# Decoder layer: self-attention, cross-attention, gated MLP and retrieved expert rows

A Trainium2 kernel in raw Bass, and a series of changes to it. Each change is traced through the code, then its result is given.

For each of eight batches the kernel projects and rotates queries and keys, runs 32 causal self-attention units and eight cross-attention units, then a gated MLP in 16 chunks and a sum of expert rows fetched in 128 gathers. PE does the matmuls and transposes into the PSUM tensors `S`, `T`, `O` and `M`, while ACT does exponentials and PSUM copies, DVE reductions, norms and expert steps, and Pool gathers rows and stores results. SP streams weight pieces through a six-slot `ring`, and a slot is reloaded only after a semaphore count shows that its last matmul is done. Expert steps of units 8 to 15 are deferred into the next batch, spread over the places of `PLACES`, and ACT and DVE walk the same step numbers there. Counting semaphores order all engines, and `at(b, per_batch, k)` gives the count awaited in batch b.

## The inputs

The reference program's inputs, by name, type and shape:

~~~text
x: float32 [8, 512, 512]
ctx_1024: float32 [8, 120, 512]
L0_attn_Wq: float32 [512, 512]
L0_attn_Wk: float32 [512, 512]
L0_attn_Wv: float32 [512, 512]
L0_attn_Wo: float32 [512, 512]
L0_attn_bo: float32 [512]
L0_xattn_Wq: float32 [512, 512]
L0_xattn_bq: float32 [512]
L0_xattn_Wk: float32 [512, 512]
L0_xattn_bk: float32 [512]
L0_xattn_Wv: float32 [512, 512]
L0_xattn_bv: float32 [512]
L0_xattn_Wo: float32 [512, 512]
L0_xattn_bo: float32 [512]
L0_ffn_Wq: float32 [512, 512]
L0_ffn_keys: float32 [4, 128, 2, 64]
L0_ffn_down_embed: float32 [8192, 512]
L0_ffn_up_embed: float32 [8192, 512]
L0_ffn_Wg: float32 [2048, 512]
L0_ffn_Wu: float32 [2048, 512]
L0_ffn_Wd: float32 [512, 2048]
~~~

## The kernel

This version passes the check below. Parts that the changes do not touch are left out, as marked.

~~~python
from contextlib import ExitStack
import numpy as np
import concourse.bass as bass
from concourse import mybir
from concourse.alu_op_type import AluOpType as ALU
F32 = mybir.dt.float32
F16 = mybir.dt.float16
BF16 = mybir.dt.bfloat16
I32 = mybir.dt.int32
U32 = mybir.dt.uint32
ACT = mybir.ActivationFunctionType
AX = mybir.AxisListType
P = 128
B = 8
N = 512
D = 512
TT = N // P
CC = D // P
H = 16
HD = D // H
LKV = 120
EPS = 1e-5
SELF_SCALE = 1.0 / HD
CROSS_SCALE = float(HD) ** -0.5
CAUSAL_ADD = -10000.0
HUGE = 2.0 ** 60
PAIRS = H // 2
SELF_UNITS = TT * PAIRS
CROSS_UNITS = TT * 2
UNITS = SELF_UNITS + CROSS_UNITS
EH = 4
KEYS = 128
TOPK = 8
EXPERTS = 8192
SEL = EH * TOPK
EROW = 2 * D
LAST = EXPERTS - 1
INTER = 2048
CHUNKS = INTER // P
PIECE = 1024
RING = 6
W_Q, W_K, W_V, W_O, W_K2, W_V2, W_Q2, W_O2, W_FQ = range(0, 18, 2)
W_MLP = 18
PIECES = W_MLP + 3 * (CHUNKS // 2)
assert PIECES % RING == 0
LAPS = PIECES // RING
SLOTS = 16
GATHERS = TT * SEL
EUNITS = TT * EH
STEPS = 2 * TOPK + 2
AHEAD = 2
NOW_UNITS = 8
NOW_STEPS = NOW_UNITS * STEPS
NOW = NOW_UNITS * TOPK
MLP_STEPS = [12] * 2 + [13] * 8 + [10, 6]
assert len(MLP_STEPS) == CHUNKS - TT and sum(MLP_STEPS) == NOW_STEPS
ROTATIONS = 2 * CC
PLACES = ([9]
          + [3] * ROTATIONS + [2]
          + [0, 2, 2, 2, 2, 2, 0, 0]
          + [1, 0, 1, 5, 0, 0, 1, 1]
          + [1, 1, 2, 5, 1, 1, 2, 2]
          + [2, 2, 3, 6, 1, 1, 3, 3]
          + [10, 12, 14]
          + [1, 1, 1, 1, 6, 1, 6, 1])
START, FIRST_ROTATION = 0, 1
BESIDE_V = FIRST_ROTATION + ROTATIONS
FIRST_SELF = BESIDE_V + 1
BESIDE_OUT = FIRST_SELF + SELF_UNITS
BESIDE_NORM, BESIDE_Q2 = BESIDE_OUT + 1, BESIDE_OUT + 2
FIRST_CROSS = BESIDE_Q2 + 1
assert len(PLACES) == FIRST_CROSS + CROSS_UNITS and sum(PLACES) == (EUNITS - NOW_UNITS) * STEPS
assert PLACES[START] <= TOPK + 1
SELF_END = SELF_UNITS + 6
def deferred_steps(place):
    first = NOW_STEPS + sum(PLACES[:place])
    return range(first, first + PLACES[place])
def cross_tile(i):
    return (i + 1) % TT
def mlp_steps(k):
    first = sum(MLP_STEPS[:k - TT])
    return range(first, first + MLP_STEPS[k - TT])
def rows_left(steps):
    unit, s = divmod(steps, STEPS)
    return unit * TOPK + max(0, s - TOPK - 2) // 2 * 2
def deferred_rows(place):
    before = NOW_STEPS + sum(PLACES[:place])
    after = before + PLACES[place]
    return range(min(GATHERS, rows_left(before) + SLOTS), min(GATHERS, rows_left(after) + SLOTS))
def at(b, per_batch, k):
    return b * per_batch + k
def earlier(b):
    return not (isinstance(b, int) and b == 0)
def decoder_layer(nc, x_tok, x_feat, ctx_feat, pieces, keys, table, rows, cols, consts, out, NB=B):
    with ExitStack() as ctx:
        def sb(name, shape, dt=F32):
            return ctx.enter_context(nc.sbuf_tensor(name, shape, dt))
        def ps(name, shape):
            return ctx.enter_context(nc.psum_tensor(name, shape, F32))
        def sem(name):
            return ctx.enter_context(nc.semaphore(name))
# ... lines 102 to 175 left out
        invalid = glast
        glsum = sb("glsum", [P, TT])
        S = [ps("S0", [P, 2, 512]), ps("S1", [P, 2, 512])]
        T = ps("T", [P, 2, 512])
        O = ps("O", [P, 512])
        M = ps("M", [P, 512])
        accs = [S[0][:, 0], S[0][:, 1], S[1][:, 0], S[1][:, 1]]
        gu_banks = [(T[:, 0], T[:, 1]), (O[:, :], M[:, :])]
        rot_banks = [O[:, :], M[:, :]]
        v_bank = lambda t: T[:, 0] if t == 0 else M[:, :]
        fq_banks = [T[:, 0], T[:, 1], O[:, :], M[:, :]]
        spread_bank = lambda n: M[:, :] if n < 2 * TT - 1 else accs[3]
        EARLY, LATE = slice(0, N - P), slice(N - P, N)
        CROSS_EARLY, CROSS_LATE = slice(P, N), slice(0, P)
        const_in, const_ready, rows_clear = sem("const_in"), sem("const_ready"), sem("rows_clear")
        w_in = [sem(f"w_in{i}") for i in range(RING)]
        x_in, xT_in, ctx_in = sem("x_in"), sem("xT_in"), sem("ctx_in")
        row_in = [sem(f"row_in{i}") for i in range(SLOTS)]
        out_done = [sem(f"out_done{i}") for i in range(TT)]
# ... lines 195 to 211 left out
        NCONST = 15
        @block.sync
        def _(sp):
            for dst, src in ((identf[:, :], consts[:, 0:128]), (rotate[:, :], consts[:, 128:256]),
# ... lines 216 to 224 left out
                             (bcols[:, 0, :], cols[:, 0:CC]), (bcols[:, 1, :], cols[:, CC:2 * CC])):
                sp.dma_start(dst, src).then_inc(const_in, 16)
            def load(k):
                sp.dma_start(ring[:, k % RING, :], pieces[k]).then_inc(w_in[k % RING], 16)
            def batch(b):
                if earlier(b):
                    sp.wait_ge(proj_done, at(b, 12, 0))
                sp.dma_start(xT[:, :, :], x_feat[b]).then_inc(xT_in, 16)
                if earlier(b):
                    sp.wait_ge(y_ready, at(b, 8, 0))
                sp.dma_start(xres[:, :, :], x_tok[b]).then_inc(x_in, 16)
                if earlier(b):
                    sp.wait_ge(kv2_done, at(b, 2, 0))
                sp.dma_start(ctxT[:, :, :], ctx_feat[b]).then_inc(ctx_in, 16)
                for k in range(RING):
                    if earlier(b) and k % 3 < 2:
                        sp.wait_ge(gu_done, at(b, CHUNKS, 2 * (k // 3) - 2))
                    if earlier(b) and k % 3 == 2:
                        sp.wait_ge(down_done, at(b, CHUNKS, 2 * (k // 3) - 2))
                    load(k)
                for h in range(4):
                    sp.wait_ge(proj_done, at(b, 12, 2 * h + 2))
                    load(W_O + h)
                sp.wait_ge(proj_done, at(b, 12, 12))
                load(W_V2)
                load(W_V2 + 1)
                sp.wait_ge(oproj_done, at(b, 8, TT))
                load(W_Q2)
                load(W_Q2 + 1)
                sp.wait_ge(kv2_done, at(b, 2, 2))
                for k in range(W_O2, W_MLP):
                    load(k)
                for h in range(2):
                    sp.wait_ge(q2_done, at(b, CC, 2 * h + 2))
                    load(W_MLP + h)
                sp.wait_ge(oproj_done, at(b, 8, 8))
                load(W_MLP + 2)
                load(W_MLP + 3)
                for h in range(2):
                    sp.wait_ge(qf_done, at(b, CC, 2 * h + 2))
                    load(W_MLP + 4 + h)
                for g in range(2, CHUNKS // 2):
                    sp.wait_ge(gu_done, at(b, CHUNKS, 2 * g - 2))
                    load(W_MLP + 3 * g)
                    load(W_MLP + 3 * g + 1)
                    sp.wait_ge(down_done, at(b, CHUNKS, 2 * g - 2))
                    load(W_MLP + 3 * g + 2)
            batch(0)
            with sp.Fori(1, NB) as b:
                batch(b)
            for t in range(TT):
                sp.wait_ge(out_done[t], 16 * NB)
        @block.tensor
        def _(pe):
            mm = nc.tensor.matmul
            def weights(b, k):
                pe.wait_ge(w_in[k % RING], at(b, 16 * LAPS, 16 * (k // RING + 1)))
                return ring[:, k % RING, :].rearrange("p (c f) -> p c f", c=CC)
            def by_feature(b, dst, piece, j, rhs):
                w = weights(b, piece + j // 2)
                for c in range(CC):
                    last = mm(dst, lhsT=w[:, c, (j % 2) * P:(j % 2 + 1) * P], rhs=rhs[:, c, :],
                              start=(c == 0), stop=(c == CC - 1))
                return last
            def by_token_half(b, dst, piece, lhs, h):
                w = weights(b, piece + h)
                for c in range(CC):
                    last = mm(dst[:, h * 256:(h + 1) * 256], lhsT=lhs[:, c, :], rhs=w[:, c, :],
                              start=(c == 0), stop=(c == CC - 1))
                return last
            def by_token(b, dst, piece, lhs):
                by_token_half(b, dst, piece, lhs, 0)
                return by_token_half(b, dst, piece, lhs, 1)
            def project_qk(b, i):
                if i == 0:
                    pe.wait_ge(xT_in, at(b, 16, 16))
                if i < 2:
                    if earlier(b):
                        pe.wait_ge(hid_ready, at(b, CHUNKS, -1))
                else:
                    pe.wait_ge(qk0_ready, at(b, 8, i - 1))
                by_feature(b, T[:, i % 2], W_Q if i < 4 else W_K, i % 4, xT).then_inc(proj_done, 1)
            def rotate_qk(b, i):
                pe.wait_ge(qk0_ready, at(b, 8, i + 1))
                if i < 2:
                    if earlier(b):
                        pe.wait_ge(hid_ready, at(b, CHUNKS, 0))
                else:
                    pe.wait_ge(rot_used, at(b, 8, i - 1))
                mm(rot_banks[i % 2], lhsT=rotate[:, :], rhs=qk0[:, i % 2, :], start=True, stop=True).then_inc(rot_done, 1)
            def project_v(b, t, h):
                if t == 0 and h == 0:
                    pe.wait_ge(qk0_ready, at(b, 8, 7))
                if t >= 2 and h == 0:
                    pe.wait_ge(v_ready, at(b, TT, t))
                last = by_token_half(b, v_bank(t), W_V, xT[:, :, t * P:(t + 1) * P], h)
                if h == 1:
                    last.then_inc(proj_done, 1)
            def self_scores(b, u):
                t, p = divmod(u, PAIRS)
                width = (t + 1) * P
                if u == 0:
                    pe.wait_ge(rope_ready, at(b, 8, 8))
                    if earlier(b):
                        pe.wait_ge(acc_taken, at(b, TT, 0))
                if u >= 2:
                    pe.wait_ge(p_ready, at(b, UNITS, u - 1))
                for hh in range(2):
                    r = 64 * (p % 2) + 32 * hh
                    q = qT[r:r + 32, p // 2, t * P:width]
                    if t > 0:
                        mm(S[u % 2][:, hh, 0:t * P], lhsT=q, rhs=kT[r:r + 32, p // 2, 0:t * P], start=True, stop=True)
                    mm(S[u % 2][:, hh, t * P:width], lhsT=q, rhs=kT[r:r + 32, p // 2, t * P:width], start=True, stop=False)
                for hh in range(2):
                    last = mm(S[u % 2][:, hh, t * P:width], lhsT=identh[:, :], rhs=maskh[:, :], start=False, stop=True)
                last.then_inc(s_done, 1)
            def self_turn(b, u):
                t = u // PAIRS
                pe.wait_ge(p_ready, at(b, UNITS, u + 1))
                for hh in range(2):
                    if u == 0:
                        pe.wait_ge(v_ready, at(b, TT, 1))
                    else:
                        pe.wait_ge(pt_ready, at(b, 2 * UNITS, 2 * (u - 1) + hh + 1))
                    for k in range(t + 1):
                        last = nc.tensor.transpose(T[:, hh, k * P:(k + 1) * P], prob[:, u % 2, hh, k * P:(k + 1) * P],
                                                   identf[:, :])
                    last.then_inc(t_done, 1)
            def self_values(b, u):
                t, p = divmod(u, PAIRS)
                if p == 0:
                    pe.wait_ge(v_ready, at(b, TT, t + 1))
                if p == 0 and t > 0:
                    pe.wait_ge(attn_ready, at(b, 8, t))
                pe.wait_ge(pt_ready, at(b, 2 * UNITS, 2 * u + 2))
                for k in range(t + 1):
                    for hh in range(2):
                        h = 2 * p + hh
                        r = 64 * (p % 2) + 32 * hh
                        last = mm(O[r:r + HD, (p // 2) * P:(p // 2 + 1) * P], lhsT=vtok[:, k, h * HD:(h + 1) * HD],
                                  rhs=pT[:, u % 2, hh, k * P:(k + 1) * P], start=(k == 0), stop=(k == t))
                last.then_inc(pv_done, 1)
            def spread_sums(b, n):
                pe.wait_ge(rinv_ready, at(b, 8, n + 1))
                if n == 0:
                    pe.wait_ge(v_ready, at(b, TT, TT))
                if 0 < n <= TT:
                    pe.wait_ge(xt_ready, at(b, 8, n))
# ... lines 373 to 378 left out
            def project_out(b, n):
                pe.wait_ge(attn_ready, at(b, 8, n + 1))
                if n == 2 * TT - 1:
                    pe.wait_ge(y_ready, at(b, 8, n))
                by_token(b, M[:, :], W_O if n < TT else W_O2, attnT).then_inc(oproj_done, 1)
            def turn_norm(b, n):
                pe.wait_ge(xn_ready, at(b, 8, n + 1))
                src = xres[:, n, :] if n < TT else x2[:, cross_tile(n - TT), :]
                dst = M[:, :] if n < TT else accs[n - TT]
                for c in range(CC):
                    last = nc.tensor.transpose(dst[:, c * P:(c + 1) * P], src[:, c * P:(c + 1) * P], identf[:, :])
                last.then_inc(xt_done, 1)
            def project_k2(b):
                pe.wait_ge(ctx_in, at(b, 16, 16))
                pe.wait_ge(pt_ready, at(b, 2 * UNITS, 2 * SELF_UNITS - 1))
                for j in range(CC):
                    last = by_feature(b, T[:, 0, j * LKV:(j + 1) * LKV], W_K2, j, ctxT)
                last.then_inc(kv2_done, 1)
            def project_v2(b, h):
                if h == 0:
                    pe.wait_ge(pt_ready, at(b, 2 * UNITS, 2 * SELF_UNITS))
                last = by_token_half(b, T[0:LKV, 1], W_V2, ctxT, h)
                if h == 1:
                    last.then_inc(kv2_done, 1)
            def by_feature_split(b, dst, piece, j, rhs, columns):
                w = weights(b, piece + j // 2)
                for c in range(CC):
                    last = mm(dst[:, columns], lhsT=w[:, c, (j % 2) * P:(j % 2 + 1) * P], rhs=rhs[:, c, columns],
                              start=(c == 0), stop=(c == CC - 1))
                return last
            def project_q2_early(b, j):
                if j == 0:
                    pe.wait_ge(xt_ready, at(b, 8, TT - 1))
                if j == 2:
                    pe.wait_ge(p_ready, at(b, UNITS, SELF_UNITS))
                by_feature_split(b, accs[j], W_Q2, j, actT, EARLY)
            def project_q2_late(b, j):
                if j == 0:
                    pe.wait_ge(xt_ready, at(b, 8, TT))
                by_feature_split(b, accs[j], W_Q2, j, actT, LATE).then_inc(q2_done, 1)
            def cross_scores(b, v):
                t, g = cross_tile(v // 2), v % 2
                if v == 0:
                    pe.wait_ge(q2_ready, at(b, CC, CC))
                    pe.wait_ge(k2_ready, at(b, 1, 1))
                if v >= 2:
                    pe.wait_ge(p_ready, at(b, UNITS, SELF_UNITS + v - 1))
                for c in range(CC):
                    for hh in range(2):
                        r = 64 * g + 32 * hh
                        last = mm(S[v % 2][:, hh, c * LKV:(c + 1) * LKV], lhsT=qT[r:r + 32, c, t * P:(t + 1) * P],
                                  rhs=k2T[r:r + 32, c, :], start=True, stop=(t > 0))
                        if t == 0:
                            last = mm(S[v % 2][:, hh, c * LKV:(c + 1) * LKV], lhsT=identb[:, :], rhs=maskb[:, :],
                                      start=False, stop=True)
                last.then_inc(s_done, 1)
            def cross_turn(b, v):
                u = SELF_UNITS + v
                pe.wait_ge(p_ready, at(b, UNITS, u + 1))
                for hh in range(2):
                    if v == 0:
                        pe.wait_ge(k2_ready if hh == 0 else v2_ready, at(b, 1, 1))
                    else:
                        pe.wait_ge(pt_ready, at(b, 2 * UNITS, 2 * (u - 1) + hh + 1))
# ... lines 443 to 446 left out
            def cross_values(b, v):
                g = v % 2
                u = SELF_UNITS + v
                if g == 0:
                    pe.wait_ge(attn_ready, at(b, 8, TT + v // 2))
                for hh in range(2):
                    pe.wait_ge(pt_ready, at(b, 2 * UNITS, 2 * u + hh + 1))
                    r = 64 * g + 32 * hh
                    for c in range(CC):
                        h = 4 * c + 2 * g + hh
                        last = mm(O[r:r + HD, c * P:(c + 1) * P], lhsT=v2[0:LKV, h * HD:(h + 1) * HD],
                                  rhs=pT[0:LKV, v % 2, hh, c * P:(c + 1) * P], start=True, stop=True)
                last.then_inc(pv_done, 1)
            def project_fq_early(b, j):
                if j == 0:
                    pe.wait_ge(xt_ready, at(b, 8, 8 - 1))
                if j == 3:
                    pe.wait_ge(y_ready, at(b, 8, 8))
                by_feature_split(b, fq_banks[j], W_FQ, j, actT, CROSS_EARLY)
            def project_fq_late(b, j):
                if j == 0:
                    pe.wait_ge(xt_ready, at(b, 8, 8))
                by_feature_split(b, fq_banks[j], W_FQ, j, actT, CROSS_LATE).then_inc(qf_done, 1)
            def similarities(b, t):
                if t == 0:
# ... lines 472 to 498 left out
            def batch(b):
                for i in range(8):
                    project_qk(b, i)
                    if i == 1 and earlier(b):
                        down(b - 1, CHUNKS - 1)
                    if i >= 1:
                        rotate_qk(b, i - 1)
                for h in range(2):
                    project_v(b, 0, h)
                rotate_qk(b, 7)
                for u in range(SELF_END):
                    tile, stage = divmod(u - PAIRS, PAIRS)
                    if u < SELF_UNITS:
                        self_scores(b, u)
                    if 1 <= u < 2 * TT - 1:
                        project_v(b, (u + 1) // 2, (u + 1) % 2)
                    if u == SELF_UNITS:
                        self_values(b, u - 2)
                    if 1 <= u <= SELF_UNITS:
                        self_turn(b, u - 1)
                    if stage == 1 and tile >= 0:
                        spread_sums(b, tile)
                    if 2 <= u <= SELF_UNITS + 1 and u != SELF_UNITS:
                        self_values(b, u - 2)
                    if u == SELF_UNITS + 2:
                        project_k2(b)
                    if stage == 3 and tile >= 0:
                        project_out(b, tile)
                    if stage == 6 and tile >= 0:
                        turn_norm(b, tile)
                for j in range(CC):
                    project_q2_early(b, j)
                turn_norm(b, TT - 1)
                project_v2(b, 0)
                for j in range(CC):
                    project_q2_late(b, j)
                project_v2(b, 1)
                for v in range(CROSS_UNITS + 3):
                    if v < CROSS_UNITS:
                        cross_scores(b, v)
                    if v == CROSS_UNITS:
                        cross_values(b, v - 2)
                    if 1 <= v <= CROSS_UNITS:
                        cross_turn(b, v - 1)
                    if v >= 3 and v % 2 == 1:
                        spread_sums(b, TT + v // 2 - 1)
                    if 2 <= v <= CROSS_UNITS + 1 and v != CROSS_UNITS:
                        cross_values(b, v - 2)
                    if v >= 4 and v % 2 == 0:
                        project_out(b, TT + v // 2 - 2)
# ... lines 549 to 567 left out
        def _(act):
            def copy(dst, src, bias=0.0, scale=1.0):
                return nc.scalar.activation(dst, src, ACT.Identity, bias=bias, scale=scale)
            def expert_silu(b, q):
                t, h = divmod(q, EH)
                act.wait_ge(act_in_ready, at(b, EUNITS, q + 1))
                part = slice(h * TOPK, (h + 1) * TOPK)
                if q < NOW_UNITS:
                    nc.scalar.activation(act_out[:, t, part], act_in[:, t, part], ACT.Silu).then_inc(silu_ready, 1)
                else:
                    nc.scalar.activation(act_out[:, t, part], act_in[:, t, part], ACT.Exp, scale=-1.0).then_inc(silu_ready, 1)
            def expert_silus(b, steps):
                for n in steps:
                    if n % STEPS == TOPK - AHEAD:
                        expert_silu(b, n // STEPS)
            def take_turned(b, u, rows_, width):
                for hh in range(2):
                    act.wait_ge(t_done, at(b, 2 * UNITS, 2 * u + hh + 1))
                    if u >= 2:
                        act.wait_ge(pv_done, at(b, UNITS, u - 1))
                    copy(pT[0:rows_, u % 2, hh, 0:width], T[0:rows_, hh, 0:width]).then_inc(pt_ready, 1)
            def self_exp(b, u):
                t, p = divmod(u, PAIRS)
                width = (t + 1) * P
                act.wait_ge(nmax_ready, at(b, UNITS, u + 1))
                for hh in range(2):
                    h = 2 * p + hh
                    last = nc.scalar.activation(prob[:, u % 2, hh, 0:width], S[u % 2][:, hh, 0:width], ACT.Exp,
                                                bias=nmax[:, u % 2, hh:hh + 1], accum_out=rsum[:, t % 2, h:h + 1])
                last.then_inc(p_ready, 1)
            def cross_exp(b, v):
                t, g = divmod(v, 2)
                act.wait_ge(nmax_ready, at(b, UNITS, SELF_UNITS + v + 1))
                for hh in range(2):
                    for c in range(CC):
                        h = 4 * c + 2 * g + hh
                        last = nc.scalar.activation(prob[:, v % 2, hh, c * LKV:(c + 1) * LKV],
                                                    S[v % 2][:, hh, c * LKV:(c + 1) * LKV], ACT.Exp,
                                                    bias=nmax[:, v % 2, hh * CC + c:hh * CC + c + 1],
                                                    accum_out=rsum[:, t % 2, h:h + 1])
                last.then_inc(p_ready, 1)
            def take_v(b, t):
                act.wait_ge(proj_done, at(b, 12, 9 + t))
                copy(vtok[:, t, :], v_bank(t)).then_inc(v_ready, 1)
            def take_spread(b, n):
                act.wait_ge(spread_done, at(b, 8, n + 1))
                copy(rinvs[:, :], spread_bank(n)).then_inc(spread_ready, 1)
            def take_norm(b, n):
                act.wait_ge(xt_done, at(b, 8, n + 1))
                t = n if n < TT else cross_tile(n - TT)
                src = M[:, :] if n < TT else accs[n - TT]
                copy(actT[:, :, t * P:(t + 1) * P], src.rearrange("p (c k) -> p c k", c=CC)).then_inc(xt_ready, 1)
            def batch(b, first):
                for i in range(8):
                    act.wait_ge(proj_done, at(b, 12, i + 1))
                    if i >= 2:
                        act.wait_ge(rot_done, at(b, 8, i - 1))
                        act.wait_ge(cosq_ready, at(b, 8, i - 1))
                    copy(qk0[:, i % 2, :], T[:, i % 2], scale=SELF_SCALE if i < 4 else 1.0).then_inc(qk0_ready, 1)
                    if not first and i >= 1:
                        expert_silus(b - 1, deferred_steps(i - 1))
                take_v(b, 0)
                if not first:
                    for place in (BESIDE_V - 2, BESIDE_V - 1, BESIDE_V):
                        expert_silus(b - 1, deferred_steps(place))
                for u in range(SELF_END):
                    if 1 <= u <= SELF_UNITS:
                        take_turned(b, u - 1, P, ((u - 1) // PAIRS + 1) * P)
                    if u < SELF_UNITS:
                        self_exp(b, u)
                    if u in (2, 4, 6):
                        take_v(b, u // 2)
                    tile, stage = divmod(u - PAIRS, PAIRS)
                    if stage == 1 and tile >= 0:
                        take_spread(b, tile)
                    if u < SELF_UNITS and not first:
                        expert_silus(b - 1, deferred_steps(FIRST_SELF + u))
                    if u == SELF_UNITS + 2:
                        act.wait_ge(kv2_done, at(b, 2, 1))
                        for j in range(CC):
                            last = copy(k2T[:, j, :], T[:, 0, j * LKV:(j + 1) * LKV], bias=bcols[:, 1, j:j + 1])
# ... lines 649 to 654 left out
                    expert_silus(b - 1, deferred_steps(BESIDE_NORM))
                    expert_silus(b - 1, deferred_steps(BESIDE_Q2))
                take_norm(b, TT - 1)
                for j in range(CC):
                    act.wait_ge(q2_done, at(b, CC, j + 1))
                    copy(qT[:, j, :], accs[j], bias=bq_scaled[:, j:j + 1], scale=CROSS_SCALE).then_inc(q2_ready, 1)
                for v in range(CROSS_UNITS + 2):
                    if 1 <= v <= CROSS_UNITS:
                        take_turned(b, SELF_UNITS + v - 1, LKV, CC * P)
                    if v < CROSS_UNITS:
                        cross_exp(b, v)
                    if v >= 3 and v % 2 == 1:
                        take_spread(b, TT + v // 2 - 1)
                    if v < CROSS_UNITS and not first:
                        expert_silus(b - 1, deferred_steps(FIRST_CROSS + v))
                for t in range(TT):
                    take_norm(b, TT + t)
                for j in range(CC):
                    act.wait_ge(qf_done, at(b, CC, j + 1))
                    copy(kT[:, j, :], fq_banks[j]).then_inc(qf_ready, 1)
                for t in range(TT):
                    act.wait_ge(sim_done, at(b, TT, t + 1))
                    copy(vp[:, t * 1024:(t + 1) * 1024].rearrange("p (j k) -> p j k", j=2), S[t % 2][:, :, :]).then_inc(sim_ready, 1)
                for k in range(CHUNKS):
                    act.wait_ge(gu_done, at(b, CHUNKS, k + 1))
                    if k >= 2:
                        act.wait_ge(hid_ready, at(b, CHUNKS, k - 1))
                    nc.scalar.activation(gate[k % 2], gu_banks[k % 2][0], ACT.Silu).then_inc(gate_ready, 1)
                    if k == TT - 1:
                        act.wait_ge(shifted_ready, at(b, TT, TT))
                        nc.scalar.activation(expo[:, :, :, :], expo[:, :, :, :], ACT.Exp).then_inc(expo_ready, 1)
                    if k >= TT:
                        expert_silus(b, mlp_steps(k))
            act.wait_ge(const_ready, 1)
            batch(0, True)
            with act.Fori(1, NB) as b:
# ... lines 691 to 694 left out
        def _(dve):
            count = [0]
            def link(ins):
                mark(ins)
                dve.wait_ge(dve_chain, count[0])
            def mark(ins):
                count[0] += 1
                ins.then_inc(dve_chain, 1)
            def clear_links():
                dve.sem_clear(dve_chain)
                count[0] = 0
            v = nc.vector
            bc = lambda ap, axis, shape: ap.unsqueeze(axis).to_broadcast(shape)
            def rope(b, i):
                dve.wait_ge(rot_done, at(b, 8, i + 1))
                v.tensor_tensor(rot[i % 2], rot_banks[i % 2], sin[:, :], ALU.mult).then_inc(rot_used, 1)
                dst = (qT if i < 4 else kT)[:, i % 4, :]
                dve.wait_ge(cosq_ready, at(b, 8, i + 1))
                dve.wait_ge(rot_used, at(b, 8, i + 1))
                v.tensor_tensor(dst, dst, rot[i % 2], ALU.add).then_inc(rope_ready, 1)
            def self_max(b, u):
                width = (u // PAIRS + 1) * P
                dve.wait_ge(s_done, at(b, UNITS, u + 1))
                v.tensor_reduce(out=nmax[:, u % 2, 0:2], in_=S[u % 2][:, :, 0:width], axis=AX.X, op=ALU.max,
                                negate=True).then_inc(nmax_ready, 1)
            def cross_max(b, w):
                dve.wait_ge(s_done, at(b, UNITS, SELF_UNITS + w + 1))
                v.tensor_reduce(out=nmax[:, w % 2, 0:8].rearrange("p (h c) -> p h c", h=2),
                                in_=S[w % 2][:, :, 0:CC * LKV].rearrange("p h (c k) -> p h c k", c=CC), axis=AX.X,
                                op=ALU.max, negate=True).then_inc(nmax_ready, 1)
            def invert_sums(b, n):
                dve.wait_ge(p_ready, at(b, UNITS, PAIRS * (n + 1) if n < TT else SELF_UNITS + 2 * (n - TT + 1)))
                link(v.reciprocal(rinv[:, :], rsum[:, n % 2, :]))
                v.tensor_copy(rinvs[:, :].rearrange("p (h d) -> p h d", h=H),
                              bc(rinv[:, :], 2, [P, H, HD])).then_inc(rinv_ready, 1)
            def divide(b, n):
                dve.wait_ge(pv_done, at(b, UNITS, PAIRS * (n + 1) if n < TT else SELF_UNITS + 2 * (n - TT + 1)))
                dve.wait_ge(spread_ready, at(b, 8, n + 1))
                v.tensor_tensor(attnT[:, :, :].rearrange("p c k -> p (c k)"), O[:, :], rinvs[:, :],
                                ALU.mult).then_inc(attn_ready, 1)
            def norm_stats(src, slot):
                link(v.bn_stats(out=stats[:, :], in_=src))
                link(v.bn_aggr(out=mv[:, slot, :], in_=stats[:, :]))
# ... lines 738 to 751 left out
            def norm_apply(src, dst, slot):
                return v.tensor_scalar(dst, src, mv[:, slot, 0:1], rstd[:, slot:slot + 1], ALU.subtract, ALU.mult)
            def residual_sum(b, n):
                t = n if n < TT else cross_tile(n - TT)
                dst = xres[:, t, :] if n < TT else x2[:, t, :]
                dve.wait_ge(xb_ready if n < TT else xb2_ready, at(b, TT, t + 1))
                dve.wait_ge(oproj_done, at(b, 8, n + 1))
                v.tensor_tensor(dst, M[:, :], xres[:, t, :], ALU.add).then_inc(y_ready, 1)
                dve.wait_ge(y_ready, at(b, 8, n + 1))
                norm_stats(dst, 0)
            def residual_norm(b, n):
                dst = xres[:, n, :] if n < TT else x2[:, cross_tile(n - TT), :]
                norm_scale(1)
                norm_apply(dst, dst, 0).then_inc(xn_ready, 1)
# ... lines 766 to 810 left out
            def dot(b, q, e):
                t = q // EH
                g = q * TOPK + e
                e += q % EH * TOPK
                dve.wait_ge(row_in[g % SLOTS], at(b, 16 * (GATHERS // SLOTS), 16 * (g // SLOTS + 1)))
                return v.tensor_tensor_reduce(out=rowsG[:, g % SLOTS, 0:D], in0=rowsG[:, g % SLOTS, 0:D],
                                              in1=x2[:, t, :], scale=1.0, scalar=0.0, op0=ALU.mult, op1=ALU.add,
                                              accum_out=dots[:, t, e:e + 1])
            def expert_step(b, n):
# ... lines 820 to 844 left out
                else:
# ... lines 846 to 849 left out
                    if e == 0 and q < NOW_UNITS:
                        base = x2[:, t, :]
                        if earlier(b):
                            dve.wait_ge(out_done[t], at(b, 16, 0))
                    if e % 2 == 0 and e > 0:
                        dve.wait_ge(rows_used, at(b, GATHERS // 2, g // 2))
                    ins = v.scalar_tensor_tensor(out=y3[:, t, :], in0=rowsG[:, g % SLOTS, D:EROW],
                                                 scalar=gvalid[:, t, e:e + 1], in1=base, op0=ALU.mult, op1=ALU.add)
# ... lines 858 to 861 left out
            def finish(b):
                link(v.tensor_reduce(out=glsum[:, :], in_=glast[:, :, :], axis=AX.X, op=ALU.add))
                dve.wait_ge(rows_used, at(b, GATHERS // 2, GATHERS // 2))
                for t in range(TT):
                    link(v.scalar_tensor_tensor(out=y3[:, t, :], in0=last_up[:, :], scalar=glsum[:, t:t + 1],
                                                in1=y3[:, t, :], op0=ALU.mult, op1=ALU.add))
                    norm_stats(y3[:, t, :], t)
                norm_scale(TT)
                for t in range(TT):
                    norm_apply(y3[:, t, :], y3[:, t, :], t).then_inc(out_ready, 1)
            def deferred(b, place):
                for n in deferred_steps(place):
                    expert_step(b - 1, n)
            def add_mlp(b):
                dve.wait_ge(down_done, at(b, CHUNKS, CHUNKS))
                dve.wait_ge(rows_used, at(b, GATHERS // 2, NOW // 2))
                for t in range(TT):
                    begun = t * EH < NOW_UNITS
                    if not begun and earlier(b):
                        dve.wait_ge(out_done[t], at(b, 16, 0))
                    v.tensor_tensor(y3[:, t, :], y3[:, t, :] if begun else x2[:, t, :], accs[t],
                                    ALU.add).then_inc(acc_taken, 1)
                dve.wait_ge(acc_taken, at(b, TT, TT))
            def hidden(b, k):
                dve.wait_ge(gate_ready, at(b, CHUNKS, k + 1))
                if k >= 2:
                    dve.wait_ge(down_done, at(b, CHUNKS, k - 1))
                v.tensor_tensor(hid[k % 2], gate[k % 2], gu_banks[k % 2][1], ALU.mult).then_inc(hid_ready, 1)
            def batch(b, first):
                if not first:
                    deferred(b, START)
                    add_mlp(b - 1)
                for i in range(ROTATIONS):
                    rope(b, i)
                    if not first:
                        deferred(b, FIRST_ROTATION + i)
                if not first:
                    deferred(b, BESIDE_V)
                for u in range(SELF_END):
                    tile, stage = divmod(u - PAIRS, PAIRS)
                    if stage == 4 and tile >= 0:
                        residual_sum(b, tile)
                    if u < SELF_UNITS:
                        self_max(b, u)
                    if stage == 0 and tile >= 0:
                        invert_sums(b, tile)
                    if stage == 1 and tile >= 0:
                        divide(b, tile)
                    if stage == 5 and tile >= 0:
                        residual_norm(b, tile)
                    if u < SELF_UNITS and not first:
                        deferred(b, FIRST_SELF + u)
                    if u == SELF_UNITS + 2 and not first:
                        deferred(b, BESIDE_OUT)
                if not first:
                    deferred(b, BESIDE_NORM)
                    deferred(b, BESIDE_Q2)
                dve.wait_ge(kv2_done, at(b, 2, 2))
                v.tensor_tensor(v2[0:LKV, :], T[0:LKV, 1], bv2_all[0:LKV, :], ALU.add).then_inc(v2_ready, 1)
                for w in range(CROSS_UNITS + 5):
                    if w >= 5 and w % 2 == 1:
                        residual_sum(b, TT + w // 2 - 2)
                    if w < CROSS_UNITS:
                        cross_max(b, w)
                    if w >= 2 and w % 2 == 0 and w // 2 - 1 < TT:
                        invert_sums(b, TT + w // 2 - 1)
                    if w >= 3 and w % 2 == 1 and w // 2 - 1 < TT:
                        divide(b, TT + w // 2 - 1)
                    if w >= 6 and w % 2 == 0:
                        residual_norm(b, TT + w // 2 - 3)
                    if w < CROSS_UNITS and not first:
                        deferred(b, FIRST_CROSS + w)
                if not first:
                    finish(b - 1)
                for k in range(CHUNKS):
                    if k < TT:
                        route(b, k)
                    if k == TT:
                        for e in range(AHEAD):
                            dot(b, 0, e)
# ... lines 942 to 946 left out
                clear_links()
            dve.wait_ge(const_in, 16 * NCONST)
            link(v.tensor_copy(identh[:, :], identf[:, :]))
            link(v.tensor_copy(maskh[:, :], vp[:, 0:128]))
# ... lines 951 to 963 left out
        def _(pool):
# ... lines 965 to 976 left out
            def store(b, t):
                pool.wait_ge(out_ready, at(b, TT, t + 1))
                pool.sem_inc(pool_gate, 1)
                pool.dma_start(out[b, t], y3[:, t, :]).then_inc(out_done[t], 16)
            def deferred(b, place):
                for n in deferred_rows(place):
                    gather(b - 1, n)
            def batch(b, first):
# ... lines 985 to 1000 left out
                for t in range(TT):
                    pool.wait_ge(xt_done, at(b, 8, t + 1))
                    g.tensor_tensor(xres[:, t, :], xres[:, t, :], bo2_all[:, :], ALU.add).then_inc(xb2_ready, 1)
                if not first:
                    for place in range(FIRST_CROSS, len(PLACES)):
# ... lines 1006 to 1020 left out
def _pieces(w):
    wt = w.T.reshape(CC, P, -1)
    n = wt.shape[2] // 256
    return wt.reshape(CC, P, n, 256).transpose(2, 1, 0, 3).reshape(n, P, PIECE)
# ... lines 1025 to 1038 left out
    return c
def kernel(**inputs):
    import concourse.bacc as _bacc
    from concourse.bass_utils import run_bass_kernel_spmd as _run
    a = {k: np.asarray(v) for k, v in inputs.items()}
    x, c = a["x"], a["ctx_1024"]
    wg, wu = _pieces(a["L0_ffn_Wg"]), _pieces(a["L0_ffn_Wu"])
    wd = a["L0_ffn_Wd"].T.reshape(CHUNKS // 2, 2, P, D).transpose(0, 2, 1, 3).reshape(CHUNKS // 2, P, PIECE)
    pieces = [_pieces(a[n]) for n in ("L0_attn_Wq", "L0_attn_Wk", "L0_attn_Wv", "L0_attn_Wo", "L0_xattn_Wk",
                                      "L0_xattn_Wv", "L0_xattn_Wq", "L0_xattn_Wo", "L0_ffn_Wq")]
    pieces.append(np.stack([wg, wu, wd], axis=1).reshape(-1, P, PIECE))
    arrays = {
        "x_tok": x.reshape(B, TT, P, D).transpose(0, 2, 1, 3),
        "x_feat": x.transpose(0, 2, 1).reshape(B, CC, P, N).transpose(0, 2, 1, 3),
        "ctx_feat": c.transpose(0, 2, 1).reshape(B, CC, P, LKV).transpose(0, 2, 1, 3),
        "pieces": np.concatenate(pieces),
        "keys": a["L0_ffn_keys"].reshape(2, 2, KEYS, 2, 64).transpose(1, 4, 3, 0, 2).reshape(P, 4 * KEYS),
        "table": np.concatenate([a["L0_ffn_down_embed"], a["L0_ffn_up_embed"]], axis=1),
        "rows": np.stack([a["L0_attn_bo"], a["L0_xattn_bo"], a["L0_xattn_bv"]]),
# ... lines 1058 to 1062 left out
    args = [nc.dram_tensor(k, v.shape, mybir.dt.from_np(v.dtype), kind="ExternalInput").ap() for k, v in arrays.items()]
    out = nc.dram_tensor("out_dram", (B, TT, P, D), F32, kind="ExternalOutput").ap()
# ... lines 1065 to 1068 left out
~~~

## The check

Each version is built for the chip and then run in the instruction-level simulator with its race detector on. The run must end, and the outputs must be finite and agree with the reference within bounds. A version can fail by a data race (a PSUM bank conflict among them), a semaphore race, a deadlock, NaN or inf, wrong values, a read of memory that it has not written, or a refusal by the build. The simulator fills memory that was never written with NaN and refuses most reads of bytes that still belong to an earlier tile.

## Change 1, to the kernel above

~~~diff
--- before.py
+++ after.py
@@ -898,17 +898,20 @@
                 if not first:
                     deferred(b, BESIDE_V)
                 for u in range(SELF_END):
-                    tile, stage = divmod(u - PAIRS, PAIRS)
-                    if stage == 4 and tile >= 0:
-                        residual_sum(b, tile)
                     if u < SELF_UNITS:
                         self_max(b, u)
+                    tile, stage = divmod(u - PAIRS, PAIRS)
                     if stage == 0 and tile >= 0:
                         invert_sums(b, tile)
                     if stage == 1 and tile >= 0:
                         divide(b, tile)
+                    if stage == 4 and tile >= 0:
+                        residual_sum(b, tile)
                     if stage == 5 and tile >= 0:
                         residual_norm(b, tile)
+                    if u == SELF_UNITS + 5:
+                        dve.wait_ge(kv2_done, at(b, 2, 2))
+                        v.tensor_tensor(v2[0:LKV, :], T[0:LKV, 1], bv2_all[0:LKV, :], ALU.add).then_inc(v2_ready, 1)
                     if u < SELF_UNITS and not first:
                         deferred(b, FIRST_SELF + u)
                     if u == SELF_UNITS + 2 and not first:
@@ -916,13 +919,11 @@
                 if not first:
                     deferred(b, BESIDE_NORM)
                     deferred(b, BESIDE_Q2)
-                dve.wait_ge(kv2_done, at(b, 2, 2))
-                v.tensor_tensor(v2[0:LKV, :], T[0:LKV, 1], bv2_all[0:LKV, :], ALU.add).then_inc(v2_ready, 1)
                 for w in range(CROSS_UNITS + 5):
+                    if w < CROSS_UNITS:
+                        cross_max(b, w)
                     if w >= 5 and w % 2 == 1:
                         residual_sum(b, TT + w // 2 - 2)
-                    if w < CROSS_UNITS:
-                        cross_max(b, w)
                     if w >= 2 and w % 2 == 0 and w // 2 - 1 < TT:
                         invert_sums(b, TT + w // 2 - 1)
                     if w >= 3 and w % 2 == 1 and w // 2 - 1 < TT:
~~~

The change moves `residual_sum` after `self_max` and `cross_max` in their loops, and moves the `v2` add into the self loop, ahead of the `BESIDE_NORM` and `BESIDE_Q2` steps. Two things are to be checked: whether `kv2_done` can reach its second count without any DVE step now behind that add, and whether every `s_done` awaited ahead of `residual_sum` can be posted without that sum's `y_ready`.

`project_v2(b, 1)` posts the second `kv2_done`, and PE issues it after four `project_q2_late` calls. The first of these waits for `pe.wait_ge(xt_ready, at(b, 8, TT))`, and the fourth `xt_ready` is ACT's `take_norm(b, TT - 1)`. From batch 1 on, ACT has `expert_silus(b - 1, deferred_steps(BESIDE_Q2))` ahead of that copy.

`PLACES` sums to 100 before `BESIDE_NORM` and 112 before `BESIDE_Q2`, so the two places hold steps 244 to 255 and 256 to 269. Step 258 leaves 6 modulo 18, so ACT waits there for the `act_in_ready` of unit 14, whose steps are 252 to 269. DVE has run only through step 243 when it meets the add at `u == SELF_UNITS + 5`. DVE waits for PE's `kv2_done`, PE for ACT's `xt_ready`, and ACT for DVE's steps behind the add: batch 1 deadlocks.

`self_scores(b, 12)` waits for `p_ready` 11 and precedes `turn_norm(b, 0)`; `cross_scores` at 5 and 7 waits on `p_ready` too. The moved sums close no circle.

Verdict: it deadlocks.

Result: the version deadlocked.

~~~text
DeadlockException: Deadlock detected!
simulate(): machine quiescent with 8 timeline(s) still parked — deadlock:
  Core 0: PE waits for ACT, ACT waits for DVE, DVE waits for PE.
  The program has branches, so an instruction said to be still to come may never run.
  Core 0: PE is stuck at I-3086 (EventSemaphore, just before kernel.py:406): xt_ready (Sem152) is 11 and must be >= 12. ACT I-4781 (Activation, kernel.py:570) adds 1 on each pass of its loop, and ACT is stuck in that loop at I-5081; 7 more instructions would add to it.
  Core 0: ACT is stuck at I-5081 (Activation, kernel.py:578): act_in_ready (Sem171) is 14 and must be >= 15. DVE I-6487 (TensorTensor, kernel.py:829) adds 1 on each pass of its loop, and DVE is stuck in that loop at I-7146; 23 more instructions would add to it.
[cut]
~~~

## Change 2, to the kernel above

~~~diff
--- before.py
+++ after.py
@@ -39,7 +39,7 @@
 CHUNKS = INTER // P
 PIECE = 1024
 RING = 6
-W_Q, W_K, W_V, W_O, W_K2, W_V2, W_Q2, W_O2, W_FQ = range(0, 18, 2)
+W_Q, W_K, W_V, W_O, W_K2, W_Q2, W_V2, W_O2, W_FQ = range(0, 18, 2)
 W_MLP = 18
 PIECES = W_MLP + 3 * (CHUNKS // 2)
 assert PIECES % RING == 0
@@ -56,13 +56,13 @@
 assert len(MLP_STEPS) == CHUNKS - TT and sum(MLP_STEPS) == NOW_STEPS
 ROTATIONS = 2 * CC
 PLACES = ([9]
-          + [3] * ROTATIONS + [2]
+          + [3] * 4 + [4] * 4 + [2]
           + [0, 2, 2, 2, 2, 2, 0, 0]
           + [1, 0, 1, 5, 0, 0, 1, 1]
           + [1, 1, 2, 5, 1, 1, 2, 2]
-          + [2, 2, 3, 6, 1, 1, 3, 3]
-          + [10, 12, 14]
-          + [1, 1, 1, 1, 6, 1, 6, 1])
+          + [2, 3, 3, 7, 1, 1, 3, 4]
+          + [10, 12, 10]
+          + [1, 2, 2, 1, 5, 1, 3, 0])
 START, FIRST_ROTATION = 0, 1
 BESIDE_V = FIRST_ROTATION + ROTATIONS
 FIRST_SELF = BESIDE_V + 1
@@ -182,7 +182,7 @@
         accs = [S[0][:, 0], S[0][:, 1], S[1][:, 0], S[1][:, 1]]
         gu_banks = [(T[:, 0], T[:, 1]), (O[:, :], M[:, :])]
         rot_banks = [O[:, :], M[:, :]]
-        v_bank = lambda t: T[:, 0] if t == 0 else M[:, :]
+        v_bank = lambda t: T[:, t] if t < 2 else M[:, :]
         fq_banks = [T[:, 0], T[:, 1], O[:, :], M[:, :]]
         spread_bank = lambda n: M[:, :] if n < 2 * TT - 1 else accs[3]
         EARLY, LATE = slice(0, N - P), slice(N - P, N)
@@ -246,17 +246,20 @@
                     sp.wait_ge(proj_done, at(b, 12, 2 * h + 2))
                     load(W_O + h)
                 sp.wait_ge(proj_done, at(b, 12, 12))
+                load(W_Q2)
+                load(W_Q2 + 1)
+                sp.wait_ge(oproj_done, at(b, 8, TT))
                 load(W_V2)
                 load(W_V2 + 1)
-                sp.wait_ge(oproj_done, at(b, 8, TT))
-                load(W_Q2)
-                load(W_Q2 + 1)
-                sp.wait_ge(kv2_done, at(b, 2, 2))
-                for k in range(W_O2, W_MLP):
-                    load(k)
+                sp.wait_ge(kv2_done, at(b, 2, 1))
+                load(W_O2)
+                load(W_O2 + 1)
                 for h in range(2):
                     sp.wait_ge(q2_done, at(b, CC, 2 * h + 2))
-                    load(W_MLP + h)
+                    load(W_FQ + h)
+                sp.wait_ge(kv2_done, at(b, 2, 2))
+                load(W_MLP)
+                load(W_MLP + 1)
                 sp.wait_ge(oproj_done, at(b, 8, 8))
                 load(W_MLP + 2)
                 load(W_MLP + 3)
@@ -313,9 +316,11 @@
                     pe.wait_ge(rot_used, at(b, 8, i - 1))
                 mm(rot_banks[i % 2], lhsT=rotate[:, :], rhs=qk0[:, i % 2, :], start=True, stop=True).then_inc(rot_done, 1)
             def project_v(b, t, h):
-                if t == 0 and h == 0:
-                    pe.wait_ge(qk0_ready, at(b, 8, 7))
-                if t >= 2 and h == 0:
+                if t < 2 and h == 0:
+                    pe.wait_ge(qk0_ready, at(b, 8, 7 + t))
+                if t == 2 and h == 0:
+                    pe.wait_ge(rot_used, at(b, 8, 8))
+                if t == 3 and h == 0:
                     pe.wait_ge(v_ready, at(b, TT, t))
                 last = by_token_half(b, v_bank(t), W_V, xT[:, :, t * P:(t + 1) * P], h)
                 if h == 1:
@@ -343,7 +348,7 @@
                 pe.wait_ge(p_ready, at(b, UNITS, u + 1))
                 for hh in range(2):
                     if u == 0:
-                        pe.wait_ge(v_ready, at(b, TT, 1))
+                        pe.wait_ge(v_ready, at(b, TT, hh + 1))
                     else:
                         pe.wait_ge(pt_ready, at(b, 2 * UNITS, 2 * (u - 1) + hh + 1))
                     for k in range(t + 1):
@@ -506,12 +511,16 @@
                 for h in range(2):
                     project_v(b, 0, h)
                 rotate_qk(b, 7)
+                for h in range(2):
+                    project_v(b, 1, h)
                 for u in range(SELF_END):
                     tile, stage = divmod(u - PAIRS, PAIRS)
                     if u < SELF_UNITS:
                         self_scores(b, u)
-                    if 1 <= u < 2 * TT - 1:
-                        project_v(b, (u + 1) // 2, (u + 1) % 2)
+                    if u in (1, 2):
+                        project_v(b, 2, u - 1)
+                    if u in (4, 5):
+                        project_v(b, 3, u - 4)
                     if u == SELF_UNITS:
                         self_values(b, u - 2)
                     if 1 <= u <= SELF_UNITS:
@@ -630,13 +639,14 @@
                 if not first:
                     for place in (BESIDE_V - 2, BESIDE_V - 1, BESIDE_V):
                         expert_silus(b - 1, deferred_steps(place))
+                take_v(b, 1)
                 for u in range(SELF_END):
                     if 1 <= u <= SELF_UNITS:
                         take_turned(b, u - 1, P, ((u - 1) // PAIRS + 1) * P)
                     if u < SELF_UNITS:
                         self_exp(b, u)
-                    if u in (2, 4, 6):
-                        take_v(b, u // 2)
+                    if u in (2, 5):
+                        take_v(b, 2 + u // 5)
                     tile, stage = divmod(u - PAIRS, PAIRS)
                     if stage == 1 and tile >= 0:
                         take_spread(b, tile)
@@ -1045,7 +1055,7 @@
     wg, wu = _pieces(a["L0_ffn_Wg"]), _pieces(a["L0_ffn_Wu"])
     wd = a["L0_ffn_Wd"].T.reshape(CHUNKS // 2, 2, P, D).transpose(0, 2, 1, 3).reshape(CHUNKS // 2, P, PIECE)
     pieces = [_pieces(a[n]) for n in ("L0_attn_Wq", "L0_attn_Wk", "L0_attn_Wv", "L0_attn_Wo", "L0_xattn_Wk",
-                                      "L0_xattn_Wv", "L0_xattn_Wq", "L0_xattn_Wo", "L0_ffn_Wq")]
+                                      "L0_xattn_Wq", "L0_xattn_Wv", "L0_xattn_Wo", "L0_ffn_Wq")]
     pieces.append(np.stack([wg, wu, wd], axis=1).reshape(-1, P, PIECE))
     arrays = {
         "x_tok": x.reshape(B, TT, P, D).transpose(0, 2, 1, 3),
~~~

The change swaps the `W_Q2` and `W_V2` pieces, projects the second value tile early into `T[:, 1]`, and redistributes `PLACES`. Two things are to be checked: whether each reordered `load` waits until the last matmul reading its `ring` slot is done, and whether `project_v` and `self_turn` write each bank of `T` and `M` only after its previous contents have been read.

Piece k uses slot k % 6. `W_Q2` (10, 11) replaces `W_V` in slots 4 and 5 after `proj_done` 12, posted by `project_v(b, 3, 1)`. `W_V2` (12, 13) replaces `W_O` in slots 0 and 1 after `oproj_done` 4. `W_O2` replaces `W_K2` after `project_k2` posts `kv2_done`. `W_FQ` replaces `W_Q2` after `q2_done` 2 and 4, and `W_MLP` replaces `W_V2` after the second `kv2_done`. The Trainium skill, "TensorE: Matmul & The Clock Gate", has matmuls complete in program order, so each count covers every read of its slot. The host list swaps the same two weights.

`T[:, 0]` and `T[:, 1]` last hold projections 6 and 7; value tiles 0 and 1 wait for `qk0_ready` 7 and 8. `self_turn(b, 0)` waits for `v_ready` 1, then 2, before overwriting them. `M` last holds rotation 7: tile 2 waits for `rot_used` 8, tile 3 for `v_ready` 3, and `spread_sums(b, 0)` for `v_ready` 4. ACT's `take_v` runs tiles 0 to 3 in order, so each count names its tile. `PLACES` still sums to 144, and ACT and DVE walk the same places in the same order.

Verdict: it passes the check.

Result: the version passed the check.

## Change 3, to the kernel above

~~~diff
--- before.py
+++ after.py
@@ -626,17 +626,16 @@
                     copy(qk0[:, i % 2, :], T[:, i % 2], scale=SELF_SCALE if i < 4 else 1.0).then_inc(qk0_ready, 1)
                     if not first and i >= 1:
                         expert_silus(b - 1, deferred_steps(i - 1))
-                take_v(b, 0)
-                if not first:
-                    for place in (BESIDE_V - 2, BESIDE_V - 1, BESIDE_V):
-                        expert_silus(b - 1, deferred_steps(place))
+                for t in range(TT):
+                    act.wait_ge(proj_done, at(b, 12, 9 + t))
+                    copy(vtok[:, t, :], T[:, t % 2]).then_inc(v_ready, 1)
+                    if not first and t < TT - 1:
+                        expert_silus(b - 1, deferred_steps(BESIDE_V - 2 + t))
                 for u in range(SELF_END):
                     if 1 <= u <= SELF_UNITS:
                         take_turned(b, u - 1, P, ((u - 1) // PAIRS + 1) * P)
                     if u < SELF_UNITS:
                         self_exp(b, u)
-                    if u in (2, 4, 6):
-                        take_v(b, u // 2)
                     tile, stage = divmod(u - PAIRS, PAIRS)
                     if stage == 1 and tile >= 0:
                         take_spread(b, tile)
~~~

The change makes ACT copy all four value tiles into `vtok` from alternating halves of `T` before the self loop, interleaved with the remaining `expert_silus`. Two things are to be checked: whether each copy reads the bank into which `project_v` wrote that tile, and whether PE can post every `proj_done` count awaited there before ACT's first `self_exp` posts `p_ready`.

`v_bank` returns `T[:, 0]` for tile 0 and `M[:, :]` for tiles 1 to 3, and `project_v` still writes through it. The new `copy(vtok[:, t, :], T[:, t % 2])` reads `T[:, 1]`, `T[:, 0]` and `T[:, 1]` for tiles 1 to 3. Only tile 0 matches, so `vtok` would get wrong values for the other three. Each of those copies stands behind a `proj_done` wait, so that fault shows only once the count reaches 10.

`project_v(b, 0, 1)` posts `proj_done` 9. Tile 1 is projected inside PE's self loop, half 0 at u = 1 and half 1 at u = 2, and only half 1 posts count 10. Between them PE issues `self_turn(b, 0)`, which waits for `pe.wait_ge(p_ready, at(b, UNITS, u + 1))`, a count of 1.

That count comes from `self_exp(b, 0)`, which ACT issues after all four new waits. In batch 0 ACT therefore holds with `proj_done` at 9 of 10, and PE holds with `p_ready` at 0 of 1. Each waits for the other, so the run deadlocks before any wrong tile is copied.

Verdict: it deadlocks.

Result: the version deadlocked.

~~~text
DeadlockException: Deadlock detected!
simulate(): machine quiescent with 31 timeline(s) still parked — deadlock:
  core 0 I-375: parked on SemWait { wait: SyncWait { sync_type: semaphore, id: 149, ant_name: Some("p_ready"), wait_mode: sem_ge_imm, wait_value: Some(1), wait_reg: None }, receive_overhead_ns: 12 }
  core 0 I-3932: parked on SemWait { wait: SyncWait { sync_type: semaphore, id: 132, ant_name: Some("proj_done"), wait_mode: sem_ge_imm, wait_value: Some(10), wait_reg: None }, receive_overhead_ns: 8 }
  core 0 I-3934: parked on DeviceAcquire { device: Engine { engine: Activation, component: WAIT_STAGE }, role: OTHER, parts: DeviceParts { mask: 65535, mode: 0 } }
  core 0 I-3936: parked on DeviceAcquire { device: Engine { engine: Activation, component: WAIT_STAGE }, role: OTHER, parts: DeviceParts { mask: 65535, mode: 0 } }
[cut]
~~~

## Change 4, to the kernel above

~~~diff
--- before.py
+++ after.py
@@ -56,12 +56,12 @@
 assert len(MLP_STEPS) == CHUNKS - TT and sum(MLP_STEPS) == NOW_STEPS
 ROTATIONS = 2 * CC
 PLACES = ([9]
-          + [3] * ROTATIONS + [2]
-          + [0, 2, 2, 2, 2, 2, 0, 0]
+          + [3] * ROTATIONS + [12]
+          + [0] * 8
           + [1, 0, 1, 5, 0, 0, 1, 1]
           + [1, 1, 2, 5, 1, 1, 2, 2]
           + [2, 2, 3, 6, 1, 1, 3, 3]
-          + [10, 12, 14]
+          + [6, 12, 18]
           + [1, 1, 1, 1, 6, 1, 6, 1])
 START, FIRST_ROTATION = 0, 1
 BESIDE_V = FIRST_ROTATION + ROTATIONS
~~~

The change redistributes `PLACES`, giving more deferred expert steps to `BESIDE_V` and `BESIDE_Q2` and fewer to the first eight self units and `BESIDE_OUT`. Two things are to be checked: whether every row the enlarged places read through `row_in` can be gathered within `SLOTS` without later DVE work, and whether ACT can post each `silu_ready` they need without waiting on DVE work behind them.

`PLACES` sums to 33 before `BESIDE_V`, so its 12 entries are steps 177 to 188: the end of unit 9 and s = 0 to 8 of unit 10. With dots `AHEAD` by two, the highest row read is 89. `rows_left(177)` is 76, so `deferred_rows` of earlier places reaches row 91, and row 89 reuses the slot of row 73, already left. `BESIDE_Q2` now covers 252 to 269, all of unit 14. `rows_left(252)` is 112, and 112 + 16 is 128, so all the deferred rows belong to earlier places and reuse slots left before step 252.

Step 186, the SiLU of unit 10, now lies in `BESIDE_V`. ACT meets it after `take_v(b, 0)`; DVE reaches it behind the ropes and the places beside them, and the last rope rests on `qk0_ready` 8, posted earlier by ACT. Unit 9's SiLU, step 168, is in place 6, which ACT runs at i = 7. Steps 240 and 258 lie in `BESIDE_NORM` and `BESIDE_Q2`; ACT and DVE walk both in that order, and DVE's `kv2_done` wait follows them. No SiLU waits for DVE work behind it.

Verdict: it passes the check.

Result: the version passed the check.
